# A change to a kernel

A Trainium2 kernel in raw Bass. Each change is traced through the code before it is run; then its result is given, and at the end why.

## The inputs

From the reference program:

~~~python
kernel_name = 'mk_adaln_d1_jaxref_r8_e7a46e'
~~~

The reference program's inputs, by name, type and shape:

~~~text
L0_attn_x: float32 [4, 512, 256]
L0_attn_wq: float32 [2048, 256]
L0_attn_wk: float32 [2048, 256]
L0_attn_wv: float32 [2048, 256]
L0_attn_wo: float32 [256, 2048]
L0_attn_q_norm_w: float32 [128]
L0_attn_k_norm_w: float32 [128]
L0_attn_rope_cos: float32 [256, 64]
L0_attn_rope_sin: float32 [256, 64]
L0_ffn_gate_weight: float32 [64, 256]
L0_ffn_Wg: float32 [64, 176, 256]
L0_ffn_Wu: float32 [64, 176, 256]
L0_ffn_Wd: float32 [64, 256, 176]
L0_ffn_Sg: float32 [352, 256]
L0_ffn_Su: float32 [352, 256]
L0_ffn_Sd: float32 [256, 352]
L0_c: float32 [4, 256]
L0_wmod: float32 [256, 1536]
~~~

## The kernel

This version passes the check below. Parts that the changes do not touch are left out, as marked.

~~~python
from contextlib import ExitStack
import concourse.bass as bass
from concourse import mybir
F32 = mybir.dt.float32
I32 = mybir.dt.int32
U32 = mybir.dt.uint32
F32R = mybir.dt.float32r
ALU = mybir.AluOpType
ACT = mybir.ActivationFunctionType
X = mybir.AxisListType.X
P = 128
B, T, D = 4, 512, 256
TT = T // P
NT = B * TT
NTOK = B * T
KC = D // P
H, DH = 16, 128
CAP = 50.0
E, M = 64, 176
MC = 88
MS = 352
K, NG, GS, TG = 6, 8, 8, 3
C = 96
MSC = [(0, 128), (128, 128), (256, 96)]
OFF = [0, 512, 1024, 896]
PW = 1536
EARLY = 4
RING = 8
ORING = 4
XR = 8
MR = 96
AHEAD = 7
SIDE = 12
STEPS = 58
RW = 322
TOK = D + E
NACC = 2
NACT = 5
SKIP = 8192.0
NOTOK = 4096
SPREAD = {9: (0, 3), 10: (3, 4), 11: (7, 4), 12: (11, 1), 13: (12, 4), 14: (16, 4), 15: (20, 4)}
def build(nc, x, wqkv, wo, qkw, cossin, ct, wmod, gate, sgu, sd, wgu, wd, out):
    with ExitStack() as ctx:
        def sb(name, shape, dt=F32):
            return ctx.enter_context(nc.sbuf_tensor(name, shape, dt))
        def sem(name):
            return ctx.enter_context(nc.semaphore(name))
        ps = ctx.enter_context(nc.psum_tensor("ps", [P, 8, 512], F32))
        h2_d = nc.dram_tensor("h2_rows", (NTOK, D), F32, kind="Internal").ap()
        buf_d = nc.dram_tensor("slot_rows", (E * C, RW), F32, kind="Internal").ap()
        h2t_d = nc.dram_tensor("h2_transposed", (B, P, KC * T), F32, kind="Internal").ap()
        acc_d = [nc.dram_tensor(f"acc{a}", (NTOK, D), F32, kind="Internal").ap() for a in range(NACC)]
        mod_d = nc.dram_tensor("mod_rows", (B, 4, D), F32, kind="Internal").ap()
        o95_d = nc.dram_tensor("last_rows", (E, D), F32, kind="Internal").ap()
        xs = sb("xs", [P, NT, D])
        rows = sb("rows", [P, B, 4, D])
        modt = sb("modt", [P, 4, B])
# ... lines 58 to 68 left out
        def part(n):
            v = arena2[:, at[0]:at[0] + n]
            at[0] += n
            return v
        hth = sb("hth", [P, KC, T], F32R)
        htl = sb("htl", [P, KC, T], F32R)
        wh = sb("wh", [P, KC, 3 * DH], F32R)
        wl = sb("wl", [P, KC, 3 * DH], F32R)
        xn = sb("xn", [P, TT, D])
# ... lines 78 to 92 left out
        wmods = part(KC * 6 * D).rearrange("p (k n) -> p k n", k=KC)
        mrow = part(4 * D)[0:B].rearrange("p (c d) -> p c d", c=4)
# ... lines 95 to 138 left out
        sc = sb("sc", [P, KC, B])
# ... lines 140 to 163 left out
        def gu_place(v):
            return v.rearrange("p (k m) -> p k m", k=KC)
        def wd_place(v):
            return v.rearrange("p (m d) -> p m d", m=2)
# ... lines 168 to 203 left out
        def cnt(b, n):
            return b * H + (n + 1)
        def head(n):
            return n % H if isinstance(n, int) else n
        def some(count):
            return not (isinstance(count, int) and count <= 0)
        def has_before(b):
            return not (isinstance(b, int) and b == 0)
        def is_last(b):
            return isinstance(b, int) and b == B - 1
        def ln1(b):
            return 0 if isinstance(b, int) and b == 0 else 2 * b - 1
        def ln2(b):
            return 2 * B - 1 if is_last(b) else 2 * b + 2
        def vslot(n):
            return n % 4
        SB = 4
        def sbank(b):
            return 6 if is_last(b) else SB
        @block.sync
        def _(sp):
            sp.dma_start(cts[:], ct).then_inc(s["ld_c"], 16)
            xr, nf = x.rearrange("(i p) d -> p i d", p=P), 3
            sp.dma_start(xs[:, 0:TT, :], xr[:, 0:TT, :]).then_inc(s["ld_x0"], 16)
            sp.dma_start(wmods[:, :, 0:2 * D], wmod[:, :, 0:2 * D]).then_inc(s["ld_wmod"], 16)
            sp.dma_start(wq[:, :, 0:nf, :], wqkv[:, :, 0:nf, :]).then_inc(s["ld_wq0"], 16)
            sp.dma_start(wmods[:, :, 2 * D:6 * D], wmod[:, :, 2 * D:6 * D]).then_inc(s["ld_wmod2"], 16)
            sp.dma_start(qkws[:], qkw).then_inc(s["ld_small"], 16)
            sp.dma_start(css[:], cossin).then_inc(s["ld_small"], 16)
# ... lines 233 to 246 left out
            sp.wait_ge(s["mrow_rdy"], 1)
            sp.dma_start(mod_d, mrow).then_inc(s["mrow_out"], 16)
            sp.wait_ge(s["mrow_out"], 16)
            sp.dma_start(rows[:].rearrange("p b c d -> p (b c d)"),
# ... lines 251 to 253 left out
            def batch_out(b):
                sp.wait_ge(s["hmod"], 2 * b + 2)
                sp.dma_start(h2_rows[:, bass.ds(b, 1)].squeeze(1), pay[:, :, 0:D]).then_inc(s["h2_out"], 16)
                sp.wait_ge(s["h2s_rdy"], b + 1)
                sp.dma_start(h2t_d[bass.ds(b, 1)].squeeze(0), h2s.rearrange("p k t -> p (k t)")).then_inc(s["h2t_out"], 16)
# ... lines 259 to 291 left out
            def gate_up(base, u):
                sp.wait_ge(s["gu_ps"], base + (u + 1))
                sp.dma_start(wgus[u % RING], wgu[bass.ds(base + (RING + u), 1)].squeeze(0)).then_inc(w_in[u % RING], 16)
            def last_row(base, u):
                sp.wait_ge(s["orow_rdy"], base + (u + 1))
                sp.dma_start(o95_d[bass.ds(base + u, 1)], orow[C - 1:C, u % ORING, :]).then_inc(o95s[u % ORING], 16)
            def down(base, u):
                sp.wait_ge(s["dn_ps"], base + (u + 1))
                sp.dma_start(wds[u % RING], wd[bass.ds(base + (RING + u), 1)].squeeze(0)).then_inc(w_in[u % RING], 16)
            def sp_period(base, u):
                first = isinstance(base, int) and base == 0
                last = isinstance(base, int) and base == E - XR
                if not last:
                    gate_up(base, u)
                if not (first and u < 2):
                    if not last or u < 2:
                        down(base, u - 2)
                    last_row(base, u - 2)
# ... lines 310 to 332 left out
        def _(pool):
            def hold(c):
                pool.tensor_tensor(holdp[:, c:c + 1], neghalf[:, 0:1], neghalf[:, 0:1], ALU.mult)
# ... lines 336 to 354 left out
            def ln_rstd(l):
                pool.wait_ge(s["aggr"], TT * (l + 1))
                hold(3)
                pool.tensor_scalar(rstd[:], mv[:, :, 1], 1e-5, None, ALU.add).then_inc(s["var_eps"], 1)
                pool.wait_ge(s["var_eps"], l + 1)
                pool.tensor_tensor(rstd[:], rstd[:], neghalf[:, 0:TT], ALU.pow).then_inc(s["rstd_rdy"], 1)
            def norms(b, n):
                pool.wait_ge(s["ss_rdy"], cnt(b, n))
                hold(2)
                pool.tensor_scalar(rtmp[:], ss[:], 1.0 / DH, 1e-6, ALU.mult, ALU.add).then_inc(s["r_tmp"], 1)
                pool.wait_ge(s["r_tmp"], cnt(b, n))
                pool.tensor_tensor(rn[:, bass.ds(head(n), 1), :].squeeze(1), rtmp[:], neghalf[:], ALU.pow).then_inc(s["r_rdy"], 1)
            def mask(b, n):
                pool.wait_ge(s["expd"], cnt(b, n))
                hold(0 if not isinstance(n, int) or n % 2 else 4)
                d = prob[:].rearrange("p (a c) -> p a c", a=3)[:, :, 0:P]
                pool.affine_select(out=d, in_=d, compare_op=ALU.is_ge, fill=0.0, base=0,
                                   pattern=[[0, 3], [1, P]], channel_multiplier=-1).then_inc(s["p_rdy"], 1)
                d = prob[:, OFF[3]:OFF[3] + P]
                pool.affine_select(out=d, in_=d, compare_op=ALU.is_ge, fill=0.0, base=0,
                                   pattern=[[1, P]], channel_multiplier=-1).then_inc(s["p_rdy"], 1)
            def table(ks):
                for i, k in ks:
                    pool.indirect_dma_start(buf_d, bass.IndirectOffsetOnAxis(ap=sloti[:, i * K + k:i * K + k + 1], axis=0),
                                            pay[:, i, :], None, bounds_check=E * C - 1, oob_is_err=False).then_inc(s["tabw"], 16)
            ik = [(i, k) for i in range(TT) for k in range(K)]
            def period(b, p):
# ... lines 382 to 419 left out
            pool.wait_ge(s["lrow_rdy"], 2)
            pool.indirect_dma_start(lrow[:, 0:D], None, h2_d, bass.IndirectOffsetOnAxis(ap=lidx[:, 0:1], axis=0),
                                    bounds_check=NTOK - 1, oob_is_err=False).then_inc(s["last_gat"], 16)
            for i in range(TT // 2, TT):
                pool.wait_ge(s["slot_rdy"], TT * (B - 1) + i + 1)
                table(ik[i * K:(i + 1) * K])
            for e in range(E):
                pool.wait_ge(xg_in[e % XR], 16 * (e // XR + 1))
                pool.wait_ge(s["orow_rdy"], e + 1)
                if e >= NACC:
                    pool.wait_ge(ys[e % NACC], 16 * (e // NACC))
                pool.indirect_dma_start(acc_d[e % NACC], bass.IndirectOffsetOnAxis(ap=xg[0:C, e % XR, TOK:TOK + 1].bitcast(I32), axis=0),
                                        orow[0:C, e % ORING, :], None, bounds_check=NTOK - 1, oob_is_err=False,
                                        compute_op=ALU.add).then_inc(ys[e % NACC], 16)
        @block.scalar
        def _(a):
            act_ = nc.scalar.activation
            a.wait_ge(s["ld_c"], 16)
            act_(sc[:], cts[:], ACT.Silu).then_inc(s["silu_c"], 1)
            a.wait_ge(s["silu_c"], 1)
            a.wait_ge(s["modt_ps"], 1)
            act_(modt[:].rearrange("p j b -> p (j b)"), ps[:, 0, 0:4 * B], ACT.Tanh).then_inc(s["modt_sb"], 1)
            a.wait_ge(s["modt_sb"], 1)
            act_(modt[:].rearrange("p j b -> p (j b)"), ps[:, 0, 0:4 * B], ACT.Copy).then_inc(s["modt_sb"], 1)
            def take(b, n):
                a.wait_ge(s["qkv_rdy"], cnt(b, n))
                if some(cnt(b, n - 1)):
                    a.wait_ge(s["ss_rdy"], cnt(b, n - 1))
                act_(sq, ps[:, 0:TT, 0:2 * DH].rearrange("p i (c d) -> p i c d", c=2), ACT.Square).then_inc(s["squared"], 1)
                act_(kr, ps[:, 0:TT, DH:2 * DH], ACT.Copy).then_inc(s["k_copied"], 1)
                dst = vx[:, bass.ds(vslot(n) * TT * (DH + 1), TT * (DH + 1))].rearrange("p (i d) -> p i d", i=TT)[:, :, 0:DH]
                a.wait_ge(s["ones_rdy"], 1)
                act_(dst, ps[:, 0:TT, 2 * DH:3 * DH], ACT.Copy).then_inc(s["v_copied"], 1)
            def h_high(b):
                if has_before(b):
                    a.wait_ge(s["qkv_rdy"], cnt(b - 1, H - 1))
                a.wait_ge(s["h_full"], KC * (b + 1))
                act_(hth[:], xn[:].rearrange("p i d -> p (i d)").rearrange("p (k t) -> p k t", k=KC), ACT.Copy).then_inc(s["h_high"], 1)
            def weights_high(b, n):
                if some(cnt(b, n - 1)):
                    a.wait_ge(s["qkv_rdy"], cnt(b, n - 1))
                act_(wh[:], wq[:, :, bass.ds(head(n), 1), :].squeeze(2), ACT.Copy).then_inc(s["wh_rdy"], 1)
            def cap(b, n):
                for q, (j, w) in ((1, (0, 512)), (2, (1, 384)), (2, (3, 128)), (3, (2, 256))):
                    a.wait_ge(s["s_rdy"], 3 * cnt(b, n) + (q - 3))
                    act_(prob[:, OFF[j]:OFF[j] + w], sflat[:, OFF[j]:OFF[j] + w], ACT.Tanh,
                         scale=rn[:, bass.ds(head(n), 1), TT + j:TT + j + 1].squeeze(1)).then_inc(s["capped"], 1)
            def exps(b, n):
                a.wait_ge(s["capped"], 4 * cnt(b, n))
                act_(prob[:, 0:1280], prob[:, 0:1280], ACT.Exp, scale=CAP).then_inc(s["expd"], 1)
            def out_t(b, n):
                a.wait_ge(s["ot_ps"], cnt(b, n))
                act_(ot, ps[:, 7, :], ACT.Copy).then_inc(s["ot_rdy"], 1)
            def qk_high(b, n):
                if some(cnt(b, n - 1)):
                    a.wait_ge(s["s_rdy"], 3 * cnt(b, n - 1))
                a.wait_ge(s["qt_ps"], cnt(b, n))
                act_(qth[:], ps[:, 2, :], ACT.Copy).then_inc(s["qth_rdy"], 1)
                a.wait_ge(s["kt_ps"], cnt(b, n))
                act_(kth[:], ps[:, 3, :], ACT.Copy, scale=g[:, bass.ds(head(n), 1)]).then_inc(s["kth_rdy"], 1)
            def h2_static(b):
                a.wait_ge(s["xt_ps"], ln2(b) + 1)
                act_(h2s, ps[:, sbank(b):sbank(b) + KC, :], ACT.Copy).then_inc(s["h2s_rdy"], 1)
            def route_exp(b):
                a.wait_ge(s["soft"], b + 1)
                for i in range(TT):
                    ins = act_(lg[:, i, :], ps[:, sbank(b), i * E:(i + 1) * E], ACT.Exp, bias=mx[:, i:i + 1], accum_out=rs[:, i:i + 1])
                ins.then_inc(s["rt_exp"], 1)
            def route_probs(b):
                a.wait_ge(s["sum_inv"], b + 1)
                for i in range(TT):
                    ins = act_(pay[:, i, D:TOK], lg[:, i, :], ACT.Copy, scale=rs[:, i:i + 1])
                ins.then_inc(s["probs"], 1)
            def period(b, p):
# ... lines 494 to 504 left out
                if not (is_last(b) and isinstance(p, int) and p >= H - 2):
                    take(b, p + 2)
                    if static and p == H - 3 and not is_last(b):
                        h_high(b + 1)
                    if not (is_last(b) and static and p == H - 3):
                        weights_high(b, p + 3)
# ... lines 511 to 515 left out
            weights_high(0, 0)
            h_high(0)
            take(0, 0)
            weights_high(0, 1)
# ... lines 520 to 535 left out
            def shared_silu(j):
                mw = MSC[j % 3][1]
                a.wait_ge(s["sg_ps"], j + 1)
                if j >= 2:
                    a.wait_ge(s["sa_rdy"], j - 1)
                act_(sg[0:mw, j % 2, :], ps[0:mw, 2 * (j % 2), :], ACT.Silu).then_inc(s["sg_act"], 1)
            shared_silu(0)
            shared_silu(1)
            out_t(B - 1, H - 1)
            shared_silu(2)
            shared_silu(3)
            act_(warm[:], neghalf[:, 0:1], ACT.Exp)
            h2_static(B - 1)
            route_exp(B - 1)
# ... lines 550 to 552 left out
            def e_xgt(e, base):
                a.wait_ge(s["tr1_ps"], base + e + 1)
                act_(xgt[:, e % 2], ps[:, 0, 0:KC * C].rearrange("p (k c) -> p k c", k=KC), ACT.Copy).then_inc(s["xgt_rdy"], 1)
            def e_silu(e, base):
                a.wait_ge(s["gu_ps"], base + e + 1)
                act_(gact[:, e % 2], ps[0:C, 1 + e % 2, 0:M], ACT.Silu).then_inc(s["gact_rdy"], 1)
            def e_orow(e, base):
                a.wait_ge(s["dn_ps"], base + e + 1)
                if isinstance(base, int):
                    if e >= ORING:
                        a.wait_ge(ys[e % NACC], 16 * ((e - ORING) // NACC + 1))
                        a.wait_ge(o95s[e % ORING], 16 * (e // ORING))
                else:
                    a.wait_ge(ys[e % NACC], (base + e - ORING + NACC - e % NACC) * (16 // NACC))
                    a.wait_ge(o95s[e % ORING], (base + e - e % ORING) * (16 // ORING))
                act_(orow[:, e % ORING, :], ps[0:C, 4 + e % 2, 0:D], ACT.Copy,
                     scale=xg[0:C, e % XR, bass.ds(D + (base + e), 1)]).then_inc(s["orow_rdy"], 1)
            def e_rows(e, base):
                n = e + XR - ORING
                if isinstance(base, int):
                    a.wait_ge(ys[e % NACC], 16 * ((base + e - ORING) // NACC + 1))
                else:
                    a.wait_ge(ys[e % NACC], (base + e - ORING + NACC - e % NACC) * (16 // NACC))
                a.dma_start(xg[0:C, n % XR, :], buf_d[bass.ds((base + n) * C, C), :]).then_inc(xg_in[n % XR], 16)
            def e_period(e, base):
                if e == 0 and isinstance(base, int):
                    e_xgt(0, 0)
                if not (isinstance(base, int) and base + e + 1 >= E):
                    e_xgt(e + 1, base)
                e_silu(e, base)
                if not (isinstance(base, int) and base + e < 2):
                    e_orow(e - 2, base) if e >= 2 or isinstance(base, int) else e_orow(e - 2 + XR, base - XR)
                if not isinstance(base, int) or ORING <= base + e < E - (XR - ORING):
                    e_rows(e, base)
# ... lines 587 to 596 left out
        def _(v):
            tt, ts, cp = nc.vector.tensor_tensor, nc.vector.tensor_scalar, nc.vector.tensor_copy
            def hold(c):
                nc.vector.memset(holdv[:, c:c + 1], 0.0)
            def ln_stats(l, b):
                for i in range(TT):
                    nc.vector.bn_stats(bst[:, i, :], xs[:, bass.ds(b * TT + i, 1), :].squeeze(1)).then_inc(s["stats"], 1)
                v.wait_ge(s["stats"], TT * (l + 1))
                hold(1)
                for i in range(TT):
                    nc.vector.bn_aggr(mv[:, i, :], bst[:, i, :]).then_inc(s["aggr"], 1)
            def ln_norm(l, b):
                v.wait_ge(s["aggr"], TT * (l + 1))
                v.wait_ge(s["rstd_rdy"], l + 1)
                for i in range(TT):
                    ts(xn[:, i, :], xs[:, bass.ds(b * TT + i, 1), :].squeeze(1), mv[:, i, 0:1], rstd[:, i:i + 1],
                       ALU.subtract, ALU.mult).then_inc(s["xn_rdy"], 1)
            def h_modulated(b):
                v.wait_ge(s["xt_ps"], ln1(b) + 1)
                for k in range(KC):
                    ts(full[:, k, :], ps[:, (SB if has_before(b) else 0) + k, :], modt[:, 2 + k, bass.ds(b, 1)], modt[:, k, bass.ds(b, 1)], ALU.mult, ALU.add).then_inc(s["h_full"], 1)
            full = xn[:].rearrange("p i d -> p (i d)").rearrange("p (k t) -> p k t", k=KC)
            def h_low(b):
                v.wait_ge(s["h_full"], KC * (b + 1))
                v.wait_ge(s["h_high"], b + 1)
                tt(htl[:], full, hth[:].bitcast(F32), ALU.subtract).then_inc(s["ht_rdy"], KC)
            def weights_low(b, n):
                v.wait_ge(s["wh_rdy"], cnt(b, n))
                tt(wl[:], wq[:, :, bass.ds(head(n), 1), :].squeeze(2), wh[:].bitcast(F32), ALU.subtract).then_inc(s["wl_rdy"], 1)
            def x_attended(b):
                v.wait_ge(s["y_added"], cnt(b, H - 1))
                tt(yacc, yacc, rows[:, bass.ds(b, 1), 0:1, :].squeeze(1).to_broadcast([P, TT, D]), ALU.mult).then_inc(s["x2_rdy"], 1)
                v.wait_ge(s["x2_rdy"], 2 * b + 1)
                xb = xs[:, bass.ds(b * TT, TT), :]
                tt(xb, xb, yacc, ALU.add).then_inc(s["x2_rdy"], 1)
                v.wait_ge(s["x2_rdy"], 2 * b + 2)
                hold(0)
            def h2_scaled(b):
                v.wait_ge(s["aggr"], TT * (ln2(b) + 1))
                hold(6)
                for i in range(TT):
                    nc.vector.scalar_tensor_tensor(out=xn[:, i, :], in0=xs[:, bass.ds(b * TT + i, 1), :].squeeze(1), scalar=mv[:, i, 0:1],
                                                   in1=rows[:, bass.ds(b, 1), 2:3, :].squeeze(1).squeeze(1), op0=ALU.subtract, op1=ALU.mult).then_inc(s["xn_rdy"], 1)
            def h2_modulated(b):
                v.wait_ge(s["xn_rdy"], TT * (ln2(b) + 1))
                v.wait_ge(s["rstd_rdy"], ln2(b) + 1)
                v.wait_ge(s["tables"], 16 * (1 + NACC))
                v.wait_ge(s["tab_free"], b + 1)
                hold(7)
                for i in range(TT):
                    ins = nc.vector.scalar_tensor_tensor(out=pay[:, i, 0:D], in0=xn[:, i, :], scalar=rstd[:, i:i + 1],
                                                         in1=rows[:, bass.ds(b, 1), 1:2, :].squeeze(1).squeeze(1), op0=ALU.mult, op1=ALU.add)
                ins.then_inc(s["hmod"], 2)
            v.wait_ge(s["silu_c"], 1)
            def rows_out():
                v.wait_ge(s["rows_ps"], 1)
                cp(mrow, ps[0:B, 4:6, :].rearrange("p a (u d) -> p (a u) d", d=D)).then_inc(s["rows_sb"], 1)
            def squares_sum(b, n):
                v.wait_ge(s["squared"], cnt(b, n))
                if some(cnt(b, n - 1)):
                    v.wait_ge(s["r_rdy"], cnt(b, n - 1))
                nc.vector.tensor_reduce(ss[:].rearrange("p (c i) -> p i c", c=2), sq, X, ALU.add).then_inc(s["ss_rdy"], 1)
            def q_scale(b, n):
                v.wait_ge(s["r_rdy"], cnt(b, n))
                v.wait_ge(s["v_copied"], cnt(b, n))
                tt(qn, ps[:, 0:TT, 0:DH], rn[:, bass.ds(head(n), 1), 0:TT].squeeze(1).unsqueeze(2).to_broadcast([P, TT, DH]), ALU.mult).then_inc(s["q_scaled"], 1)
            def qk_t(b, n):
                v.wait_ge(s["qth_rdy"], cnt(b, n))
                tt(qtl[:], ps[:, 2, :], qth[:].bitcast(F32), ALU.subtract).then_inc(s["qt_rdy"], 1)
                v.wait_ge(s["kth_rdy"], cnt(b, n))
                nc.vector.scalar_tensor_tensor(out=ktl[:], in0=ps[:, 3, :], scalar=g[:, bass.ds(head(n), 1)], in1=kth[:].bitcast(F32),
                                               op0=ALU.mult, op1=ALU.subtract).then_inc(s["kt_rdy"], 1)
            def y_add(b, n):
                v.wait_ge(s["y_rdy"], cnt(b, n))
                if isinstance(n, int) and n == 0:
                    cp(yacc, yps).then_inc(s["y_added"], 1)
                    return
                v.wait_ge(s["y_added"], cnt(b, n - 1))
                tt(yacc, yps, yacc, ALU.add).then_inc(s["y_added"], 1)
            def o_norm(b, n):
                v.wait_ge(s["o_rdy"], cnt(b, n))
                o3 = ps[:, 7, 0:3 * (DH + 1)].rearrange("p (i d) -> p i d", i=3)
                nc.vector.reciprocal(rden[:, 0:3], o3[:, :, DH]).then_inc(s["den_rdy"], 1)
                nc.vector.reciprocal(rden[:, 3:4], ps[:, 6, 256 + DH:257 + DH]).then_inc(s["den_rdy"], 1)
                v.wait_ge(s["den_rdy"], 2 * cnt(b, n))
                tt(on[:, 0:3, :], o3[:, :, 0:DH], rden[:, 0:3].unsqueeze(2).to_broadcast([P, 3, DH]), ALU.mult).then_inc(s["o_normed"], 1)
                ts(on[:, 3, :], ps[:, 6, 256:256 + DH], rden[:, 3:4], None, ALU.mult).then_inc(s["o_normed"], 1)
            def shared_mul(j):
                mw = MSC[j % 3][1]
                v.wait_ge(s["sg_act"], j + 1)
                if j >= NACT:
                    v.wait_ge(s["sdn_ps"], 2 * ((j - NACT) // 3 + 1))
                tt(acts[0:mw, j % NACT, :], ps[0:mw, 2 * (j % 2) + 1, :], sg[0:mw, j % 2, :], ALU.mult).then_inc(s["sa_rdy"], 1)
            rt = [0]
            def step(b, ins, wait=True):
                rt[0] += 1
                ins.then_inc(s["rt"], 1)
                if wait:
                    v.wait_ge(s["rt"], STEPS * b + rt[0])
            def e3(ap, n):
                return ap.unsqueeze(2).to_broadcast([P, TT, n])
            def max8(b, v8, src, keep):
                hold(2)
                for i in range(TT):
                    step(b, nc.vector.max(v8[:, i, :], src[:, i, :]), i == TT - 1)
                step(b, nc.vector.memset(v8[:, :, keep:8], -1.0))
            def taken(b, c, out, v8, src):
                hold(c)
                for i in range(TT):
                    step(b, nc.vector.match_replace(out[:, i, :], v8[:, i, :], src[:, i, :], -1.0), i == TT - 1)
            def route_soft(b):
                rt[0] = 0
                v.wait_ge(s["logit_ps"], b + 1)
                nc.vector.tensor_reduce(mx, ps[:, sbank(b), 0:TT * E].rearrange("p (i e) -> p i e", i=TT), X, ALU.max, negate=True).then_inc(s["soft"], 1)
            def route_groups(b):
                v.wait_ge(s["rt_exp"], b + 1)
                step(b, nc.vector.tensor_reduce(gsc.rearrange("p i n -> p (i n)"), lg.rearrange("p i (n c) -> p (i n) c", n=NG), X, ALU.max))
                nc.vector.reciprocal(rs, rs).then_inc(s["sum_inv"], 1)
                max8(b, g8, gsc, TG)
                taken(b, 4, gm, g8, gsc)
                step(b, nc.vector.scalar_tensor_tensor(out=tmp.rearrange("p i (n c) -> p (i n) c", n=NG),
                                                       in0=gm.rearrange("p i n -> p (i n)").unsqueeze(2).to_broadcast([P, TT * NG, GS]), scalar=0.0,
                                                       in1=lg.rearrange("p i (n c) -> p (i n) c", n=NG), op0=ALU.is_lt, op1=ALU.mult))
            def route_experts(b):
                max8(b, w8, tmp, K)
                taken(b, 5, left, w8, tmp)
                ts(selr[:], left, 0.0, None, ALU.is_lt).then_inc(s["sel_rdy"], 1)
            def route_counts(b):
                hold(3)
                for i in range(TT):
                    step(b, nc.vector.max_index(ei[:, i, :], w8[:, i, :], tmp[:, i, :]), i == TT - 1)
                step(b, cp(eif.rearrange("p (i k) -> p i k", i=TT), ei[:, :, 0:K]))
                step(b, cp(pay[:, :, TOK].bitcast(I32), iotat[:, bass.ds(b * TT, TT)]), False)
            def route_slots(b):
                v.wait_ge(s["sel_rdy"], b + 1)
                v.wait_ge(s["pos_rdy"], b + 1)
                posv = ps[:, sbank(b), 0:TT * E].rearrange("p (i e) -> p i e", e=E)
                step(b, ts(over, posv, float(C - 1), SKIP, ALU.is_ge, ALU.mult))
                tt(slotm, posv, iota96[:].unsqueeze(1).to_broadcast([P, TT, E]), ALU.add).then_inc(s["pos_used"], 1)
                v.wait_ge(s["pos_used"], b + 1)
                step(b, tt(slotm, over, slotm, ALU.add))
                v.wait_ge(s["tab_free"], b + 1)
                v.wait_ge(s["probs"], b + 1)
            def route_tile(b, i):
                for k in range(K):
                    ins = nc.vector.scalar_tensor_tensor(out=hit[:, k, :], in0=iotae[:], scalar=eif[:, i * K + k:i * K + k + 1], in1=slotm[:, i, :],
                                                         op0=ALU.is_equal, op1=ALU.mult, accum_out=slotf[:, i * K + k:i * K + k + 1])
                    step(b, ins, k == K - 1)
                cp(sloti[:, i * K:(i + 1) * K], slotf[:, i * K:(i + 1) * K]).then_inc(s["slot_rdy"], 1)
            def route_over(b):
                step(b, nc.vector.scalar_tensor_tensor(out=over, in0=over, scalar=1.0 / SKIP, in1=sel, op0=ALU.mult, op1=ALU.mult))
                step(b, tt(w95[:, bass.ds(b * TT, TT), :], over, pay[:, :, D:TOK], ALU.mult))
            def route_last(b):
                step(b, tt(tmp, sel, e3(iotat1[:, bass.ds(b * TT, TT)], E), ALU.mult))
                step(b, nc.vector.tensor_reduce(rmax, tmp.rearrange("p i e -> p e i"), X, ALU.max))
                tt(lastp, lastp, rmax, ALU.max).then_inc(s["lastp_upd"], 1)
                step(b, nc.vector.tensor_reduce(count, sel.rearrange("p i e -> p e i"), X, ALU.add))
                step(b, tt(carr[:], carr[:].bitcast(F32), count, ALU.add))
                v.wait_ge(s["lastp_upd"], b + 1)
            route = {4: route_soft, 5: route_groups, 6: route_experts, 7: route_counts, 8: route_slots}
            def rows_signed():
                v.wait_ge(s["rows_sb"], 1)
                ts(mrow[:, 2, :], mrow[:, 2, :], 1.0, None, ALU.add).then_inc(s["clamp"], 1)
                ts(sign, mrow[:, 0:4:3, :], 0.0, 2.0, ALU.is_ge, ALU.mult).then_inc(s["clamp"], 1)
                nc.vector.scalar_tensor_tensor(out=mrow[:, 0:4:3, :], in0=mrow[:, 0:4:3, :], scalar=-1.0, in1=mrow[:, 0:4:3, :],
                                               op0=ALU.mult, op1=ALU.max).then_inc(s["clamp"], 1)
            def rows_clamped():
                v.wait_ge(s["clamp"], 3)
                ts(mrow[:, 0:4:3, :], mrow[:, 0:4:3, :], 0.25, None, ALU.max).then_inc(s["clamp"], 1)
                v.wait_ge(s["clamp"], 4)
                nc.vector.scalar_tensor_tensor(out=mrow[:, 0:4:3, :], in0=sign, scalar=-1.0, in1=mrow[:, 0:4:3, :],
                                               op0=ALU.add, op1=ALU.mult).then_inc(s["mrow_rdy"], 1)
            def period(b, p):
                if not (is_last(b) and isinstance(p, int) and p == H - 1):
# ... lines 771 to 793 left out
                if isinstance(p, int) and not is_last(b):
                    if p == H - 4:
                        ln_stats(ln1(b + 1), b + 1)
                        ln_norm(ln1(b + 1), b + 1)
                    if p == H - 3:
                        h_modulated(b + 1)
                if not (is_last(b) and isinstance(p, int) and p >= H - 2):
                    squares_sum(b, p + 2)
                if some(cnt(b, p - 1)):
                    y_add(b, p - 1)
                o_norm(b, p)
                if is_last(b) and isinstance(p, int) and p == H - 1:
                    shared_mul(0)
                if not (is_last(b) and isinstance(p, int) and p >= H - 2):
                    q_scale(b, p + 2)
                    if isinstance(p, int) and p == H - 3 and not is_last(b):
                        h_low(b + 1)
                    if not (is_last(b) and isinstance(p, int) and p == H - 3):
                        weights_low(b, p + 3)
            v.wait_ge(s["ld_x0"], 16)
            ln_stats(0, 0)
            v.wait_ge(s["ld_small"], 32)
            tt(css[:].rearrange("p a h -> p (a h)"), css[:].rearrange("p a h -> p (a h)"), css[:].rearrange("p a h -> p (a h)"), ALU.mult).then_inc(s["g_rdy"], 1)
            tt(qkws[:, 0:1], qkws[:, 0:1], qkws[:, 1:2], ALU.mult).then_inc(s["g_rdy"], 1)
            v.wait_ge(s["g_rdy"], 2)
            tt(g[:], css[:, 0, :], css[:, 1, :], ALU.add).then_inc(s["g_rdy"], 1)
            v.wait_ge(s["g_rdy"], 3)
            ts(g[:], g[:], qkws[:, 0:1], DH ** -0.5 / CAP, ALU.mult, ALU.mult).then_inc(s["g_rdy"], 1)
            v.wait_ge(s["modt_sb"], 2)
            ts(modt[:, 2:4, :], modt[:, 2:4, :], 1.0, None, ALU.add).then_inc(s["modt_sb"], 1)
            v.wait_ge(s["g_rdy"], 4)
            v.wait_ge(s["modt_sb"], 3)
            ln_norm(0, 0)
            weights_low(0, 0)
            h_modulated(0)
            h_low(0)
            squares_sum(0, 0)
            q_scale(0, 0)
            weights_low(0, 1)
            rows_out()
            qk_t(0, 0)
            squares_sum(0, 1)
            q_scale(0, 1)
            weights_low(0, 2)
            v.wait_ge(s["consts"], 10)
            cp(trir[:], tri[:]).then_inc(s["pos_w"], 1)
            ts(onesr[:], tri[:], 0.0, 1.0, ALU.mult, ALU.add).then_inc(s["pos_w"], 1)
            v.wait_ge(s["ld_x"], 16)
            for p in range(2):
                period(0, p)
            with v.Fori(2, SIDE) as p:
                period(0, p)
            ts(carr[:], iotae[:], 0.0, None, ALU.mult).then_inc(s["carry"], 1)
            nc.vector.memset(lastp, 0.0).then_inc(s["carry"], 1)
            v.wait_ge(s["carry"], 2)
            v.wait_ge(s["rows_in"], 16)
            for b in range(B - 1):
                for p in range(SIDE, H):
                    period(b, p)
                for p in range(SIDE):
                    period(b + 1, p)
            for p in range(SIDE, H):
                period(B - 1, p)
            def x_most(b):
                v.wait_ge(s["y_added"], cnt(b, H - 2))
                xb = xs[:, b * TT:(b + 1) * TT, :]
                tt(yacc, yacc, rows[:, b, 0:1, :].to_broadcast([P, TT, D]), ALU.mult).then_inc(s["x2_rdy"], 1)
                v.wait_ge(s["x2_rdy"], 2 * b + 1)
                tt(xb, xb, yacc, ALU.add).then_inc(s["x2_rdy"], 1)
            def x_last(b):
                v.wait_ge(s["y_rdy"], cnt(b, H - 1))
                v.wait_ge(s["x2_rdy"], 2 * b + 2)
                xb = xs[:, b * TT:(b + 1) * TT, :]
                tt(yacc, yps, rows[:, b, 0:1, :].to_broadcast([P, TT, D]), ALU.mult).then_inc(s["y_added"], 1)
                v.wait_ge(s["y_added"], cnt(b, H - 1))
                tt(xb, xb, yacc, ALU.add).then_inc(s["x2_rdy"], 1)
                v.wait_ge(s["x2_rdy"], 2 * b + 3)
                hold(0)
            def shared_half(b, q):
                v.wait_ge(s["sdn_ps"], 2 * b + (q + 1))
                if b > 0:
                    v.wait_ge(s["x_shared"], b)
                tt(shr[:, 2 * q:2 * q + 2, :], ps[:, 4 + q, :].rearrange("p (i d) -> p i d", i=2),
                   rows[:, b, 3:4, :].to_broadcast([P, 2, D]), ALU.mult).then_inc(s["shr_rdy"], 1)
            def shared_res(b):
                v.wait_ge(s["shr_rdy"], 2 * b + 2)
                xb = xs[:, b * TT:(b + 1) * TT, :]
                tt(xb, xb, shr, ALU.add).then_inc(s["x_shared"], 1)
            def shared_add(b):
                shared_half(b, 0)
                shared_half(b, 1)
                shared_res(b)
# ... lines 886 to 912 left out
            v.wait_ge(s["last_in"], 1)
            ts(lastf, lastf, -1.0, 0.0, ALU.add, ALU.max).then_inc(s["last_in"], 1)
            v.wait_ge(s["last_in"], 2)
            cp(lidx[:], lastf).then_inc(s["lastp_rdy"], 1)
            shared_add(1)
            shared_mul(7)
            for q in range(4):
                v.wait_ge(s["w95_ps"], q + 1)
                cp(w95t[:, q * T:(q + 1) * T], ps[0:E, 6 + q % 2, :]).then_inc(s["w95_sb"], 1)
            shared_mul(8)
            shared_mul(9)
# ... lines 924 to 927 left out
            def e_mul(e, base):
                v.wait_ge(s["gact_rdy"], base + e + 1)
                v.wait_ge(s["gu_ps"], base + e + 1)
                tt(act[:, e % 2], ps[0:C, 1 + e % 2, M:2 * M], gact[:, e % 2], ALU.mult).then_inc(s["act_rdy"], 1)
            def e_act_t(e, base):
                v.wait_ge(s["tr2_ps"], base + e + 1)
                cp(actt[:, e % 2], ps[0:MC, 3, 0:2 * C].rearrange("p (m c) -> p m c", m=2)).then_inc(s["actt_rdy"], 1)
            def e_period(e, base):
                e_mul(e, base)
                if not (isinstance(base, int) and base + e < 1):
                    e_act_t(e - 1, base)
# ... lines 939 to 945 left out
            for b in range(B):
                sl = slice(b * TT, (b + 1) * TT)
                v.wait_ge(acc_in[b], 16 * NACC)
                tt(accs[0][:, sl], accs[0][:, sl], accs[1][:, sl], ALU.add).then_inc(s["cmb2"], 1)
                v.wait_ge(s["cmb2"], 3 * b + 1)
                v.wait_ge(s["cmb_ps"], b + 1)
                tt(accs[0][:, sl], ps[:, 2 * b:2 * b + 2, :].rearrange("p a (u d) -> p (a u) d", d=D), accs[0][:, sl], ALU.add).then_inc(s["cmb2"], 1)
                v.wait_ge(s["cmb2"], 3 * b + 2)
                tt(accs[0][:, sl], accs[0][:, sl], rows[:, b, 3:4, :].to_broadcast([P, TT, D]), ALU.mult).then_inc(s["cmb2"], 1)
                v.wait_ge(s["cmb2"], 3 * b + 3)
                tt(xs[:, sl], xs[:, sl], accs[0][:, sl], ALU.add).then_inc(s["cmb"], 1)
        @block.tensor
        def _(pe):
            mm = pe.matmul
            pe.wait_ge(s["ld_wmod"], 16)
            pe.wait_ge(s["silu_c"], 1)
            for j in range(4):
                for k in range(KC):
                    last = mm(ps[:, 0, j * B:(j + 1) * B], wmods[:, k, j * P:(j + 1) * P], sc[:, k, :], start=(k == 0), stop=(k == KC - 1))
            last.then_inc(s["modt_ps"], 1)
            def mod_rows():
                pe.wait_ge(s["ld_wmod2"], 16)
                for h in range(2):
                    for k in range(KC):
                        last = mm(ps[0:B, 4 + h, :], sc[:, k, :], wmods[:, k, 2 * D + h * T:2 * D + (h + 1) * T],
                                  start=(k == 0), stop=(k == KC - 1))
                last.then_inc(s["rows_ps"], 1)
            def xn_t(src, bank):
                for k in range(KC):
                    for i in range(TT):
                        last = pe.transpose(ps[:, bank + k, i * P:(i + 1) * P], src[:, i, k * P:(k + 1) * P], ident[:])
                last.then_inc(s["xt_ps"], 1)
            def qkv(b, n):
                before = cnt(b, n - 1)
                if some(before):
                    pe.wait_ge(s["v_copied"], before)
                    pe.wait_ge(s["q_scaled"], before)
                if isinstance(n, int) and n % H == 0:
                    pe.wait_ge(s["ht_rdy"], KC * (b + n // H + 1))
                pe.wait_ge(s["wl_rdy"], cnt(b, n))
                for i in range(TT):
                    if i == 2 and some(before):
                        pe.wait_ge(s["qt_rdy"], before)
                    if i == 3 and some(before):
                        pe.wait_ge(s["kt_rdy"], before)
                    for k in range(KC):
                        for m, (hp, wp) in enumerate(((hth, wh), (hth, wl), (htl, wh))):
                            last = mm(ps[:, i, 0:3 * DH], hp[:, k, i * P:(i + 1) * P], wp[:, k, :],
                                      start=(k == 0 and m == 0), stop=(k == KC - 1 and m == 2))
                last.then_inc(s["qkv_rdy"], 1)
            def qk_t(b, n):
                pe.wait_ge(s["q_scaled"], cnt(b, n))
                pe.wait_ge(s["v_copied"], cnt(b, n))
                for i in range(TT):
                    last = pe.transpose(ps[:, 2, i * P:(i + 1) * P], qn[:, i, :], ident[:])
                last.then_inc(s["qt_ps"], 1)
                for i in range(TT):
                    last = pe.transpose(ps[:, 3, i * P:(i + 1) * P], kr[:, i, :], ident[:])
                last.then_inc(s["kt_ps"], 1)
            def scores(b, n):
                pe.wait_ge(s["qt_rdy"], cnt(b, n))
                pe.wait_ge(s["kt_rdy"], cnt(b, n))
                if some(cnt(b, n - 2)):
                    pe.wait_ge(s["y_added"], cnt(b, n - 2))
                for j, w in ((0, 512), (1, 384), (3, 128), (2, 256)):
                    if j == 2 and some(cnt(b, n - 1)):
                        pe.wait_ge(s["o_normed"], 2 * cnt(b, n - 1))
                    for m, (kp, qp) in enumerate(((kth, qth), (kth, qtl), (ktl, qth))):
                        last = mm(sflat[:, OFF[j]:OFF[j] + w], kp[:, j * P:(j + 1) * P], qp[:, T - w:T], start=(m == 0), stop=(m == 2))
                    if j != 1:
                        last.then_inc(s["s_rdy"], 1)
            def o_t(b, n):
                pe.wait_ge(s["o_normed"], 2 * cnt(b, n))
                for i in range(TT):
                    last = pe.transpose(ps[:, 7, i * P:(i + 1) * P], on[:, i, :], ident[:])
                last.then_inc(s["ot_ps"], 1)
            def proj(b, n):
                pe.wait_ge(s["ot_rdy"], cnt(b, n))
                for i in range(TT):
                    last = mm(yps[:, i, :], ot[:, i * P:(i + 1) * P], wos[:, bass.ds(head(n), 1), :].squeeze(1), start=True, stop=True)
                last.then_inc(s["y_rdy"], 1)
            def pv(b, n):
                pe.wait_ge(s["p_rdy"], 2 * cnt(b, n))
                if some(cnt(b, n - 1)):
                    pe.wait_ge(s["ot_rdy"], cnt(b, n - 1))
                for i in range(TT):
                    o = ps[:, 7, i * (DH + 1):(i + 1) * (DH + 1)] if i < 3 else ps[:, 6, 256:257 + DH]
                    for j in range(i + 1):
                        c = OFF[j] + (i - j) * P
                        last = mm(o, prob[:, c:c + P], vx[:, bass.ds((vslot(n) * TT + j) * (DH + 1), DH + 1)],
                                  start=(j == 0), stop=(j == i))
                last.then_inc(s["o_rdy"], 1)
            pe.wait_ge(s["consts"], 4)
            def h1_t(b):
                pe.wait_ge(s["xn_rdy"], TT * (ln1(b) + 1))
                xn_t(xn, SB if has_before(b) else 0)
            def h2_t(b):
                pe.wait_ge(s["hmod"], 2 * b + 2)
                xn_t(pay, sbank(b))
            def router(b):
                pe.wait_ge(s["h2s_rdy"], b + 1)
                for i in range(TT):
                    for k in range(KC):
                        last = mm(ps[:, sbank(b), i * E:(i + 1) * E], h2s[:, k, i * P:(i + 1) * P], gates[:, k, :], start=(k == 0), stop=(k == KC - 1))
                last.then_inc(s["logit_ps"], 1)
            def positions(b):
                pe.wait_ge(s["sel_rdy"], b + 1)
                mm(ps[:, sbank(b), 0:TT * E], trir[:], selr[:].rearrange("p i e -> p (i e)"), start=True, stop=False)
                mm(ps[:, sbank(b), 0:TT * E], onesr[:], carr[:].unsqueeze(1).to_broadcast([P, TT, E]), start=False, stop=False)
                for i in range(TT - 1):
                    last = mm(ps[:, sbank(b), (i + 1) * E:TT * E], onesr[:], selr[:, i:i + 1, :].to_broadcast([P, TT - 1 - i, E]),
                              start=False, stop=(i == TT - 2))
                last.then_inc(s["pos_rdy"], 1)
            def shared_up(j):
                b, m = j // 3, j % 3
                m0, mw = MSC[m]
                if j >= 2:
                    pe.wait_ge(s["sa_rdy"], j - 1)
                for u in range(2):
                    for k in range(KC):
                        last = mm(ps[0:mw, 2 * (j % 2) + u, :], sgus[:, k, u, m0:m0 + mw], h2t[:, b, k, :], start=(k == 0), stop=(k == KC - 1))
                last.then_inc(s["sg_ps"], 1)
            def period(b, p):
# ... lines 1069 to 1074 left out
                if static and p in (3, 4, 8) and has_before(b) or static and p == H - 3 and not is_last(b):
                    pe.wait_ge(s["capped"], 4 * cnt(b, p))
                    if p == 3:
                        h2_t(b - 1)
                    elif p == 4:
                        router(b - 1)
                    elif p == 8:
                        positions(b - 1)
                    else:
# ... lines 1084 to 1086 left out
                        pe.wait_ge(s["ld_sh"], 32)
                    shared_up(p - (H - 2))
                if not (is_last(b) and static and p >= H - 2):
                    qkv(b, p + 2)
                if static and p == 3 and has_before(b):
                    pe.wait_ge(s["h2s_rdy"], b)
                if static and p == 4 and has_before(b):
                    pe.wait_ge(s["rt_exp"], b)
                if static and p == 8 and has_before(b):
                    pe.wait_ge(s["pos_used"], b)
                if static and p == H - 3 and not is_last(b):
                    pe.wait_ge(s["h_full"], KC * (b + 2))
                if some(cnt(b, p - 1)):
                    pe.wait_ge(s["capped"], 4 * cnt(b, p))
                    proj(b, p - 1)
                pv(b, p)
            h1_t(0)
            qkv(0, 0)
            mod_rows()
            qk_t(0, 0)
            qkv(0, 1)
            pe.wait_ge(s["rows_sb"], 1)
            pe.wait_ge(s["ld_wo"], 16)
            pe.wait_ge(s["ld_gate"], 16)
            for p in range(2):
                period(0, p)
            with pe.Fori(2, SIDE) as p:
                period(0, p)
            for b in range(B - 1):
                for p in range(SIDE, H):
                    period(b, p)
                for p in range(SIDE):
                    period(b + 1, p)
            for p in range(SIDE, H):
                period(B - 1, p)
            o_t(B - 1, H - 1)
            pe.wait_ge(s["y_added"], cnt(B - 1, H - 2))
            proj(B - 1, H - 1)
            def shared_down(b, qs=(0, 1)):
                pe.wait_ge(s["sa_rdy"], b * 3 + 3)
                if b > 0:
                    pe.wait_ge(s["shr_rdy"], 2 * b)
                for q in qs:
                    for i in range(2 * q, 2 * q + 2):
                        for m, (m0, mw) in enumerate(MSC):
                            last = mm(ps[:, 4 + q, (i % 2) * D:(i % 2 + 1) * D], acts[0:mw, (3 * b + m) % NACT, i * P:(i + 1) * P], sds[0:mw, m, :],
                                      start=(m == 0), stop=(m == 2))
                    last.then_inc(s["sdn_ps"], 1)
# ... lines 1135 to 1167 left out
            def tr1(e, base, use):
                pe.wait_ge(xg_in[e % XR], 16 * use)
                pe.wait_ge(s["xgt_rdy"], base + e)
                for k in range(KC):
                    last = pe.transpose(ps[:, 0, k * C:(k + 1) * C], xg[0:C, e % XR, k * P:(k + 1) * P], ident[0:C, 0:C])
                last.then_inc(s["tr1_ps"], 1)
            def gu(e, base, use):
                pe.wait_ge(s["xgt_rdy"], base + e + 1)
                pe.wait_ge(w_in[e % RING], 32 * use)
                for k in range(KC):
                    last = mm(ps[0:C, 1 + e % 2, 0:2 * M], xgt[:, e % 2, k, :], wgus[e % RING][:, k, :], start=(k == 0), stop=(k == KC - 1))
                last.then_inc(s["gu_ps"], 1)
            def tr2(e, base):
                pe.wait_ge(s["act_rdy"], base + e + 1)
                pe.wait_ge(s["actt_rdy"], base + e)
                for m in range(2):
                    last = pe.transpose(ps[0:MC, 3, m * C:(m + 1) * C], act[:, e % 2, m * MC:(m + 1) * MC], ident[0:C, 0:C])
                last.then_inc(s["tr2_ps"], 1)
            def down(e, base):
                pe.wait_ge(s["actt_rdy"], base + e + 1)
                if not (isinstance(base, int) and base + e < 2):
                    pe.wait_ge(s["orow_rdy"], base + e - 1)
                for m in range(2):
                    last = mm(ps[0:C, 4 + e % 2, 0:D], actt[:, e % 2, m, :], wds[e % RING][0:MC, m, :], start=(m == 0), stop=(m == 1))
                last.then_inc(s["dn_ps"], 1)
            def period(e, base, r):
                static = isinstance(base, int)
                if not (static and base + e + 1 >= E):
                    tr1(e + 1, base, r + 1 if e + 1 < XR else r + 2)
                gu(e, base, (XR // RING) * r + (e // RING + 1))
                if not (static and base + e < 1):
                    tr2(e + XR - 1, base - XR) if e < 1 else tr2(e - 1, base)
                if not (static and base + e < 2):
                    down(e + XR - 2, base - XR) if e < 2 else down(e - 2, base)
# ... lines 1202 to 1219 left out
def kernel(**inputs):
# ... lines 1221 to 1223 left out
    def a(name):
        return np.asarray(inputs[name])
    def headw(name):
        return a(name).reshape(H, DH, D).transpose(2, 0, 1)
# ... lines 1228 to 1247 left out
    for name, v in arrays.items():
        feed[f"in_{name}"] = c(v)
        args.append(nc.dram_tensor(f"in_{name}", v.shape, F32, kind="ExternalInput").ap())
    args.append(nc.dram_tensor("out_0", (NTOK, D), F32, kind="ExternalOutput").ap())
# ... lines 1252 to 1255 left out
~~~

## The check

Each version is built for the chip and then run in the instruction-level simulator with its race detector on. The run must end, and the outputs must be finite and agree with the reference within bounds. A version can fail by a data race, a semaphore race, a deadlock, NaN or inf, wrong values, a read of memory that it has not written, or a refusal by the build. The simulator fills memory that was never written with NaN and refuses most reads of bytes that still belong to an earlier tile. The race detector takes semaphore waits and drains, with what follows from them, as order. Queue order serves between TensorE's matmuls and transposes, except in the row-tile case below; on another engine it does not order a compute instruction's write after an earlier compute instruction's read, whatever the distance. It also counts as data races, when nothing orders them, two engines on one PSUM bank and 32-partition quadrant, reads included; two matmuls from different row tiles of one tiling mode into one bank and quadrant; and two Pool instructions in which different Q7 cores both read or both write the same 16 partitions, the cores being counted from each operand's start partition. A wait on an engine's compute instruction covers its earlier compute instructions. Most reads of SBUF or PSUM bytes last written under another tensor's name are refused, padding included.

## Change 1, to the kernel above

~~~diff
--- before.py
+++ after.py
@@ -438,9 +438,9 @@
             act_(sc[:], cts[:], ACT.Silu).then_inc(s["silu_c"], 1)
             a.wait_ge(s["silu_c"], 1)
             a.wait_ge(s["modt_ps"], 1)
-            act_(modt[:].rearrange("p j b -> p (j b)"), ps[:, 0, 0:4 * B], ACT.Tanh).then_inc(s["modt_sb"], 1)
+            act_(modt[:].rearrange("p j b -> p (j b)"), ps[:, 2, 0:4 * B], ACT.Tanh).then_inc(s["modt_sb"], 1)
             a.wait_ge(s["modt_sb"], 1)
-            act_(modt[:].rearrange("p j b -> p (j b)"), ps[:, 0, 0:4 * B], ACT.Copy).then_inc(s["modt_sb"], 1)
+            act_(modt[:].rearrange("p j b -> p (j b)"), ps[:, 2, 0:4 * B], ACT.Copy).then_inc(s["modt_sb"], 1)
             def take(b, n):
                 a.wait_ge(s["qkv_rdy"], cnt(b, n))
                 if some(cnt(b, n - 1)):
@@ -453,8 +453,9 @@
             def h_high(b):
                 if has_before(b):
                     a.wait_ge(s["qkv_rdy"], cnt(b - 1, H - 1))
-                a.wait_ge(s["h_full"], KC * (b + 1))
-                act_(hth[:], xn[:].rearrange("p i d -> p (i d)").rearrange("p (k t) -> p k t", k=KC), ACT.Copy).then_inc(s["h_high"], 1)
+                for k in range(KC):
+                    a.wait_ge(s["h_full"], KC * b + k + 1)
+                    act_(hth[:, k, :], xn[:].rearrange("p i d -> p (i d)").rearrange("p (k t) -> p k t", k=KC)[:, k, :], ACT.Copy).then_inc(s["h_high"], 1)
             def weights_high(b, n):
                 if some(cnt(b, n - 1)):
                     a.wait_ge(s["qkv_rdy"], cnt(b, n - 1))
@@ -617,9 +618,9 @@
                     ts(full[:, k, :], ps[:, (SB if has_before(b) else 0) + k, :], modt[:, 2 + k, bass.ds(b, 1)], modt[:, k, bass.ds(b, 1)], ALU.mult, ALU.add).then_inc(s["h_full"], 1)
             full = xn[:].rearrange("p i d -> p (i d)").rearrange("p (k t) -> p k t", k=KC)
             def h_low(b):
-                v.wait_ge(s["h_full"], KC * (b + 1))
-                v.wait_ge(s["h_high"], b + 1)
-                tt(htl[:], full, hth[:].bitcast(F32), ALU.subtract).then_inc(s["ht_rdy"], KC)
+                for k in range(KC):
+                    v.wait_ge(s["h_high"], KC * b + k + 1)
+                    tt(htl[:, k, :], full[:, k, :], hth[:, k, :].bitcast(F32), ALU.subtract).then_inc(s["ht_rdy"], 1)
             def weights_low(b, n):
                 v.wait_ge(s["wh_rdy"], cnt(b, n))
                 tt(wl[:], wq[:, :, bass.ds(head(n), 1), :].squeeze(2), wh[:].bitcast(F32), ALU.subtract).then_inc(s["wl_rdy"], 1)
@@ -650,7 +651,7 @@
             v.wait_ge(s["silu_c"], 1)
             def rows_out():
                 v.wait_ge(s["rows_ps"], 1)
-                cp(mrow, ps[0:B, 4:6, :].rearrange("p a (u d) -> p (a u) d", d=D)).then_inc(s["rows_sb"], 1)
+                cp(mrow, ps[0:B, 6:8, :].rearrange("p a (u d) -> p (a u) d", d=D)).then_inc(s["rows_sb"], 1)
             def squares_sum(b, n):
                 v.wait_ge(s["squared"], cnt(b, n))
                 if some(cnt(b, n - 1)):
@@ -812,6 +813,13 @@
                         weights_low(b, p + 3)
             v.wait_ge(s["ld_x0"], 16)
             ln_stats(0, 0)
+            ln_norm(0, 0)
+            v.wait_ge(s["modt_sb"], 2)
+            ts(modt[:, 2:4, :], modt[:, 2:4, :], 1.0, None, ALU.add).then_inc(s["modt_sb"], 1)
+            weights_low(0, 0)
+            v.wait_ge(s["modt_sb"], 3)
+            h_modulated(0)
+            h_low(0)
             v.wait_ge(s["ld_small"], 32)
             tt(css[:].rearrange("p a h -> p (a h)"), css[:].rearrange("p a h -> p (a h)"), css[:].rearrange("p a h -> p (a h)"), ALU.mult).then_inc(s["g_rdy"], 1)
             tt(qkws[:, 0:1], qkws[:, 0:1], qkws[:, 1:2], ALU.mult).then_inc(s["g_rdy"], 1)
@@ -819,20 +827,13 @@
             tt(g[:], css[:, 0, :], css[:, 1, :], ALU.add).then_inc(s["g_rdy"], 1)
             v.wait_ge(s["g_rdy"], 3)
             ts(g[:], g[:], qkws[:, 0:1], DH ** -0.5 / CAP, ALU.mult, ALU.mult).then_inc(s["g_rdy"], 1)
-            v.wait_ge(s["modt_sb"], 2)
-            ts(modt[:, 2:4, :], modt[:, 2:4, :], 1.0, None, ALU.add).then_inc(s["modt_sb"], 1)
             v.wait_ge(s["g_rdy"], 4)
-            v.wait_ge(s["modt_sb"], 3)
-            ln_norm(0, 0)
-            weights_low(0, 0)
-            h_modulated(0)
-            h_low(0)
             squares_sum(0, 0)
             q_scale(0, 0)
             weights_low(0, 1)
-            rows_out()
             qk_t(0, 0)
             squares_sum(0, 1)
+            rows_out()
             q_scale(0, 1)
             weights_low(0, 2)
             v.wait_ge(s["consts"], 10)
@@ -961,13 +962,13 @@
             pe.wait_ge(s["silu_c"], 1)
             for j in range(4):
                 for k in range(KC):
-                    last = mm(ps[:, 0, j * B:(j + 1) * B], wmods[:, k, j * P:(j + 1) * P], sc[:, k, :], start=(k == 0), stop=(k == KC - 1))
+                    last = mm(ps[:, 2, j * B:(j + 1) * B], wmods[:, k, j * P:(j + 1) * P], sc[:, k, :], start=(k == 0), stop=(k == KC - 1))
             last.then_inc(s["modt_ps"], 1)
             def mod_rows():
                 pe.wait_ge(s["ld_wmod2"], 16)
                 for h in range(2):
                     for k in range(KC):
-                        last = mm(ps[0:B, 4 + h, :], sc[:, k, :], wmods[:, k, 2 * D + h * T:2 * D + (h + 1) * T],
+                        last = mm(ps[0:B, 6 + h, :], sc[:, k, :], wmods[:, k, 2 * D + h * T:2 * D + (h + 1) * T],
                                   start=(k == 0), stop=(k == KC - 1))
                 last.then_inc(s["rows_ps"], 1)
             def xn_t(src, bank):
@@ -1010,6 +1011,8 @@
                 for j, w in ((0, 512), (1, 384), (3, 128), (2, 256)):
                     if j == 2 and some(cnt(b, n - 1)):
                         pe.wait_ge(s["o_normed"], 2 * cnt(b, n - 1))
+                    elif j == 2:
+                        pe.wait_ge(s["rows_sb"], 1)
                     for m, (kp, qp) in enumerate(((kth, qth), (kth, qtl), (ktl, qth))):
                         last = mm(sflat[:, OFF[j]:OFF[j] + w], kp[:, j * P:(j + 1) * P], qp[:, T - w:T], start=(m == 0), stop=(m == 2))
                     if j != 1:
@@ -1102,10 +1105,9 @@
                 pv(b, p)
             h1_t(0)
             qkv(0, 0)
-            mod_rows()
             qk_t(0, 0)
             qkv(0, 1)
-            pe.wait_ge(s["rows_sb"], 1)
+            mod_rows()
             pe.wait_ge(s["ld_wo"], 16)
             pe.wait_ge(s["ld_gate"], 16)
             for p in range(2):
~~~

### Trace

1. Diff in order.
 - ACT: the two `modt` activations read `ps[:, 2, 0:16]` instead of bank 0.
 - ACT `h_high`: one Copy per k, waits `h_full` at `KC*b+k+1`, and increments `h_high` KC times per batch.
 - DVE `h_low`: split by k, waits `h_high` at `KC*b+k+1`, drops its own `h_full` wait, and increments `ht_rdy` by 1 each.
 - DVE `rows_out`: reads banks 6 and 7, partitions 0-3.
 - DVE prologue: `ln_norm(0,0)`, the `modt` add, `weights_low(0,0)`, `h_modulated(0)` and `h_low(0)` move before the `g` work. `rows_out()` moves after `squares_sum(0,1)`.
 - PE: the `modt` matmuls write bank 2 and `mod_rows` writes banks 6, 7. `scores` gains `elif j == 2: wait rows_sb 1`. `mod_rows()` moves after `qkv(0,1)`, and the bare `rows_sb` wait goes.

2. Bank 2 for `modt`: which instruction reuses it first? `h1_t(0)` writes banks 0 and 1 and can now run during the ACT reads of bank 2. Those are different banks. `qkv(0,0)` writes bank 2 at i=2, behind `ht_rdy` >= 2. DVE gives `ht_rdy` only after `modt_sb` >= 2, which is reached when Tanh and Copy have both completed. The bank is free by then. The four matmul groups open and close one at a time, so clearing the bank's bits breaks no open group.

3. Does `modt_sb` admit a mixed count? ACT gives 1 and 2, and DVE gives 3 only after seeing 2. `h_modulated(0)` reads `modt` after `wait_ge(s["modt_sb"], 3)`. No other increment can reach those values early.

4. `ln_norm(0,0)` moved up. It waits `aggr` >= 4 and `rstd_rdy` >= 1. Pool's `ln_rstd` needs `aggr` >= 4, produced by `ln_stats(0,0)` just ahead. The call site in Pool's prologue is left out. `xn` is then read by `h1_t(0)` after `xn_rdy` >= 4, and rewritten by `h_modulated(0)` after `xt_ps` >= 1. That orders both directions.

5. Is there a cycle around `weights_low(0,0)`? It waits `wh_rdy` >= 1. ACT issues `weights_high(0,0)` before `h_high(0)`, and `some(cnt(0,-1))` is `some(0)`, false. So ACT can supply it before it blocks on `h_full`. DVE then writes full[0] and full[1], giving `h_full` 1 and 2. ACT answers with `h_high` 1 and 2, and DVE gives `ht_rdy` 1 and 2. The chain advances.

6. Counts for later batches. At b=1 `h_high` waits `h_full` 3 then 4. The DVE increments stand at 2 after batch 0, so 3 means k=0 of batch 1. `h_low(1)` waits `h_high` 3, 4. At b=3 both use 7, 8. PE waits `ht_rdy` >= KC*(b+n//H+1): 2, 4, 6, 8, always the full pair. Printed waits on `h_high` occur only in `h_low`.

7. Is the removed `h_full` wait missed, since the Trainium skill (VectorE page) says the DRAIN after every DVE op does not make a same-engine read-after-write safe? `h_high` at KC*b+k+1 is incremented by an ACT instruction that itself waited for `h_full` KC*b+k+1. DVE's wait therefore carries completion of `full[:, k, :]`. The k=1 write does not touch slice k=0.

8. Overwriting `hth` and `htl` in batch b: ACT still waits `qkv_rdy` at `cnt(b-1, H-1)` before its first Copy, so PE has finished all readers. DVE inherits that through `h_high`. The later rewrite of `xn` by `h2_scaled` needs both DVE reads complete: PE's `qkv` waits for the full `ht_rdy`, and DVE later waits on `squared`, which follows that `qkv`.

9. `g` is now computed after `h_low(0)`. Who reads it first? ACT's Copy into `kth` waits `kt_ps` >= 1. PE's `qk_t(0,0)` waits `q_scaled` >= 1, and `q_scale(0,0)` stands after `v.wait_ge(s["g_rdy"], 4)`. DVE's own `ktl` read is behind the same wait. Covered.

10. `mod_rows` in banks 6, 7. Before it PE has used banks 0-3 only. `rows_out` waits `rows_ps` >= 1. Concurrent ACT work in `take(0,1)` reads banks 0-3. The next writers of 6 and 7 are `scores` j=2 and `pv`. The definition of `sflat` is left out; OFF[2]=1024 with width 256, beside `o` at `ps[:, 6, 256:...]`, agrees with bank 6. For b=0, n=0, `cnt(0,-1)` = 0, so the `elif` runs: bank 6 waits for `rows_sb` >= 1. `pv(0,0)` needs `p_rdy` >= 2, hence `expd`, hence `s_rdy` from `scores(0,0)`, and so comes after that PE wait. Bank 7 is closed as well.

11. Banks 4 and 5 lost the earlier `rows_sb` wait. Nothing of `mod_rows` lies there any more, and `scores(0,0)` j=0, 1, 3 are its first writers. For b=1, n=0, `cnt` is 16 and the old `o_normed` wait applies. In the Fori, n is symbolic, `some` is true, so the wait is 2*n and already covers everything.

12. Deadlock around the moved `rows_out`? PE: `qkv(0,0)`, `qk_t(0,0)`, `qkv(0,1)`, `mod_rows`. `qkv(0,1)` needs `wl_rdy` 2, `qt_rdy` 1 and `kt_rdy` 1, all given by DVE before `rows_out`. `squares_sum(0,1)` needs `squared` 2, from ACT after `qkv_rdy` 2, and `r_rdy` 1. `mod_rows` needs only `ld_wmod2`. Then `q_scale(0,1)` and `weights_low(0,2)` follow; nothing PE needs up to `rows_ps` sits behind `rows_out`.

13. `mod_rows` reads `wmods` later, while `wmods` and `mrow` are pieces of `arena2`. Which later pieces share those bytes is left out, as are the SP lines 233-246 and the start of PE `period`. `rows_signed` waits `rows_sb` 1, `mrow_rdy` follows, and SP's output waits on it, so `mrow` itself is ordered.

14. Legality: `hth[:, k, :]` and its bitcast are unit-stride SBUF slices. Each split `tt` has two SBUF inputs starting at partition 0. `rows_out` has one PSUM input, with the same shape as before.

15. Weighing: the riskiest new access is `mod_rows` into banks 6 and 7 just ahead of the first attention head. It is closed by `elif j == 2: pe.wait_ge(s["rows_sb"], 1)`. The per-k hand-off is closed by `v.wait_ge(s["h_high"], KC * b + k + 1)`. No fault follows from the printed lines; the remaining doubt is the hidden sharing in `arena2`. A pass is the forecast.

Verdict before the run: it passes the check (chance of passing: 88 in 100).

### Result

The version passed the check. It also gave the right result on a Trainium2 chip.

## Why change 1 passed

A near version failed with a data race:

~~~text
PsumBankConflict: PSUM bank conflict (core 0): Activation READ(ps) and the earlier PE WRITE(ps) both use PSUM bank 0, partitions 0-31, and nothing orders them: the earlier instruction is PE instruction #12 and engine Activation is only synchronized with PE instructions through #8.
Prior Instruction I-5632 :  PE Matmult out=[dt.float32@ps_set+384:[[4096, 128], [1, 128]]] in=[dt.float32@ident_set:[[128, 128], [1, 128]], dt.float32@xn_set+768:[[1024, 128], [1, 128]]] start_tensor_calc=True stop_tensor_calc=True is_transpose=True tile_size=(128, 128) tile_position=(0, 0) 
[cut]
~~~

From that version to this one:

~~~diff
--- before.py
+++ after.py
@@ -439,7 +439,7 @@
             a.wait_ge(s["silu_c"], 1)
             a.wait_ge(s["modt_ps"], 1)
-            act_(modt[:].rearrange("p j b -> p (j b)"), ps[:, 0, 0:4 * B], ACT.Tanh).then_inc(s["modt_sb"], 1)
+            act_(modt[:].rearrange("p j b -> p (j b)"), ps[:, 2, 0:4 * B], ACT.Tanh).then_inc(s["modt_sb"], 1)
             a.wait_ge(s["modt_sb"], 1)
-            act_(modt[:].rearrange("p j b -> p (j b)"), ps[:, 0, 0:4 * B], ACT.Copy).then_inc(s["modt_sb"], 1)
+            act_(modt[:].rearrange("p j b -> p (j b)"), ps[:, 2, 0:4 * B], ACT.Copy).then_inc(s["modt_sb"], 1)
             def take(b, n):
                 a.wait_ge(s["qkv_rdy"], cnt(b, n))
@@ -963,5 +963,5 @@
             for j in range(4):
                 for k in range(KC):
-                    last = mm(ps[:, 0, j * B:(j + 1) * B], wmods[:, k, j * P:(j + 1) * P], sc[:, k, :], start=(k == 0), stop=(k == KC - 1))
+                    last = mm(ps[:, 2, j * B:(j + 1) * B], wmods[:, k, j * P:(j + 1) * P], sc[:, k, :], start=(k == 0), stop=(k == KC - 1))
             last.then_inc(s["modt_ps"], 1)
             def mod_rows():
~~~

Moving `ln_norm(0, 0)` ahead of `v.wait_ge(s["modt_sb"], 2)` is the dangerous part. In the passing kernel that wait came first. `xn_rdy`, and with it the transposes of `h1_t(0)` into banks 0 and 1, could only follow both ACT reads of the modulation sums. After the move, nothing orders `h1_t(0)` after those reads.

The near version kept the sums in bank 0, and its message shows the result. PE #12 is a transpose at `ps_set+384` from `xn_set+768`, which is k=0, i=3 of `h1_t(0)`. ACT was synchronized only through PE #8, the last of the 4*2 = 8 `modt` matmuls, which is what `modt_ps` covers. The message does not name the ACT instruction. It is one of the two `modt` activations: they follow the `modt_ps` wait, and ACT's next reads of bank 0, in `take(0, 0)`, wait for `qkv_rdy`, which covers the transposes.

This version puts the sums in `ps[:, 2, 0:4 * B]`. The next writer of bank 2 is `qkv(0, 0)` at i=2, behind `pe.wait_ge(s["ht_rdy"], KC * (b + n // H + 1))`, value 2. DVE issues `h_low(0)` only after its `modt_sb` waits, so both ACT reads have completed. The rule that two engines on one bank and quadrant need an order comes from the message, the stated check and the Trainium skill's PSUM page.

The trace in hindsight. The forecast was right. Step 2 decided it: `h1_t(0)` may overlap the ACT reads but uses banks 0 and 1, while bank 2 waits for `ht_rdy` >= 2. Step 15 ranked `mod_rows` in banks 6 and 7 as the riskiest access, while the near version failed on the pair that step 2 treats, the ACT reads of the `modt` sums and `h1_t(0)`.



Step 4 rested on Pool's left-out call of `ln_rstd`, step 10 on the left-out `sflat`, and step 13 left the sharing in `arena2` open. The result settles these for this kernel: the simulator's race detector found no fault in them, and the chip run gave the right result.

To carry over. When a producer is moved ahead of a semaphore wait, list the other engines' work it releases, here transposes into a PSUM bank, and check whether that wait was also what protected another engine's reads of the bank.
